# A change to a kernel

A Trainium2 kernel in Tile. Each change is traced through the code before it is run; then its result is given, and at the end why.

## The inputs

The reference program's inputs, by name, type and shape:

~~~text
x: float32 [4, 1024, 1024]
fside_BxSxS_0: float32 [4, 1024, 1024]
cond_512: float32 [4, 256]
L0_cond_w: float32 [1024]
L0_cond_u: float32 [1024]
L0_ffn_weight: float32 [1024, 1024]
L0_ffn_bias: float32 [1024]
~~~

## The kernel

This version passes the check below.

~~~python
from contextlib import ExitStack
import math
import concourse.bass as bass
import concourse.tile as tile
from concourse import mybir
from concourse.masks import make_identity
from concourse._compat import with_exitstack
F32 = mybir.dt.float32
F32R = mybir.dt.float32r
AF = mybir.ActivationFunctionType
ALU = mybir.AluOpType
AX = mybir.AxisListType
E30 = math.exp(30.0)
G_MIN = 2.0**-40
F32_MAX = 3.4028234663852886e38
@with_exitstack
def kernel_body(
    ctx: ExitStack,
    tc: tile.TileContext,
    x: bass.AP,
    kv: bass.AP,
    time_emb: bass.AP,
    w: bass.AP,
    u: bass.AP,
    weight: bass.AP,
    bias: bass.AP,
    out: bass.AP,
):
    nc = tc.nc
    P = 128
    B, T, C = x.shape
    TD = time_emb.shape[1]
    NT = T // P
    NC = C // P
    H = 512
    NH = T // H
    PER = H // P
    const = ctx.enter_context(tc.tile_pool(name="const", bufs=1))
    gpool = ctx.enter_context(tc.tile_pool(name="gpool", bufs=3 * NC))
    rows = ctx.enter_context(tc.tile_pool(name="rows", bufs=2))
    gate_rows = ctx.enter_context(tc.tile_pool(name="gate_rows", bufs=3))
    resid = ctx.enter_context(tc.tile_pool(name="resid", bufs=2))
    work = ctx.enter_context(tc.tile_pool(name="work", bufs=2))
    eu_pool = ctx.enter_context(tc.tile_pool(name="eu_pool", bufs=3))
    own = ctx.enter_context(tc.tile_pool(name="own", bufs=2))
    den_pool = ctx.enter_context(tc.tile_pool(name="den_pool", bufs=3))
    num_pool = ctx.enter_context(tc.tile_pool(name="num_pool", bufs=3))
    ps_c = ctx.enter_context(tc.tile_pool(name="ps_c", bufs=1, space=bass.MemoryType.PSUM))
    ps_k = ctx.enter_context(tc.tile_pool(name="ps_k", bufs=1, space=bass.MemoryType.PSUM))
    ps_g = ctx.enter_context(tc.tile_pool(name="ps_g", bufs=1, space=bass.MemoryType.PSUM))
    ps_o = ctx.enter_context(tc.tile_pool(name="ps_o", bufs=2, space=bass.MemoryType.PSUM))
    ps_t = ctx.enter_context(tc.tile_pool(name="ps_t", bufs=1, space=bass.MemoryType.PSUM))
    k_rows = {}
    sg_rows = {}
    x_res = {}
    x_pairs = {}
    k_ps = {}
    sg_ps = {}
    dens = {}
    nums = {}
    eus = {}
    euks = {}
    gated = {}
    inits = {}
    prods = {}
    z_sb = {}
    turned = {}
    w_rows = {}
    def log_exp_tables():
        nc.scalar.preload_act_table_set("natural_log_exp_and_others")
    def column_block(t, g):
        b, cc = divmod(g, NC)
        return t[b, :, cc * P : (cc + 1) * P].rearrange("(n p) c -> p n c", p=P)
    def load_k(g):
        t = rows.tile([P, NT, P], F32, tag="k_rows", name=f"k_rows_{g}")
        nc.sync.dma_start(out=t, in_=column_block(kv, g))
        k_rows[g] = t
    def load_gate(g):
        t = gate_rows.tile([P, NT, P], F32, tag="sg_rows", name=f"sg_rows_{g}")
        nc.sync.dma_start(out=t, in_=column_block(x, g))
        sg_rows[g] = t
    def act_gate(g):
        nc.scalar.activation(sg_rows[g], sg_rows[g], AF.Sigmoid)
    def group(q):
        b, r = divmod(q, NH * NC)
        h, oc = divmod(r, NC)
        return b, h, oc
    def pair_of(t, q):
        b, h, oc = group(q)
        return t[b, h * H : (h + 1) * H, oc * P : (oc + 2) * P].rearrange(
            "(n p) c -> p n c", p=P
        )
    def hold(q, t):
        x_pairs[q] = t
        x_res[q], x_res[q + 1] = t[:, :, :P], t[:, :, P:]
    def stage(q):
        t = resid.tile([P, PER, 2 * P], F32, tag="x_res", name=f"staged_{q}")
        hold(q, t)
    def store(q):
        nc.sync.dma_start(out=pair_of(out, q), in_=x_pairs[q])
    def add_x(b, n):
        rows = slice(n * P, (n + 1) * P)
        nc.gpsimd.dma_start(
            out=out[b, rows, :], in_=x[b, rows, :], accum_op=ALU.add, max_dma_last_dim=8192
        )
    def column(tag, *shape):
        return const.tile([P, *shape], F32, tag=tag, name=tag)
    ident = column("ident", P)
    make_identity(nc, ident)
    setup = own.tile([P, T], F32, tag="euk", name="setup")
    wub_rows = setup[: 3 * NC, :P]
    ones = setup[:B, P : 2 * P]
    emb = setup[:B, 2 * P : 2 * P + TD]
    tf_col = const.tile([B, 1], F32, tag="tf_col", name="tf_col")
    tf_diag = const.tile([B, B], F32, tag="tf_diag", name="tf_diag")
    wub = column("wub", 3, NC)
    bias_col = wub[:, 2, :]
    half = column("half", B)
    neg_s = column("neg_s", B)
    ew = column("ew", NC)
    dec0 = column("dec0", NC)
    decay = column("decay", B, NC)
    gain = column("gain", B, NC)
    inv_g = column("inv_g", B, NC)
    ln_g = column("ln_g", B, NC)
    u_g = column("u_g", B, NC)
    top = column("top", B, NC)
    floor = column("floor", B, NC)
    bank = ps_c.tile([P, H], F32, tag="bank", name="bank")
    decay_ps = bank[:, : B * NC].rearrange("p (b n) -> p b n", n=NC)
    edge = column("edge", B, NC)
    def scalars_of_batches():
        nc.vector.memset(ones, 1.0)
        nc.vector.tensor_reduce(tf_col, emb, AX.X, ALU.add)
        nc.scalar.activation(tf_col, tf_col, AF.Sigmoid)
        log_exp_tables()
        nc.vector.tensor_scalar(tf_diag, ident[:B, :B], tf_col, None, ALU.mult)
        tf = ps_t.tile([P, B], F32, tag="turned", name="tf")
        nc.tensor.matmul(tf, ones, tf_diag, start=True, stop=True)
        return tf
    def scalars_of_channels():
        wub_ps = ps_g.tile([P, T], F32, tag="sgT", name="wub_ps")
        nc.tensor.transpose(wub_ps[:, : 3 * NC], wub_rows, ident[: 3 * NC, : 3 * NC])
        nc.vector.tensor_copy(wub, wub_ps[:, : 3 * NC].rearrange("p (i n) -> p i n", n=NC))
        nc.scalar.activation(ew, wub[:, 0, :], AF.Exp)
        nc.scalar.activation(dec0, ew, AF.Exp, scale=-1.0)
    def over_batches(t):
        return t.unsqueeze(1).to_broadcast([P, B, NC])
    def scalars_of_both(tf):
        nc.vector.tensor_scalar(half, tf, 0.5, 0.5, ALU.mult, ALU.add)
        nc.vector.tensor_mul(
            decay, over_batches(dec0), half.unsqueeze(2).to_broadcast([P, B, NC])
        )
        nc.vector.tensor_scalar(gain, decay, -1.0, 1.0, ALU.mult, ALU.add)
        nc.vector.scalar_tensor_tensor(gain, decay, 1.0, gain, ALU.add, ALU.mult)
        nc.vector.tensor_scalar(gain, gain, G_MIN, None, ALU.max)
        nc.scalar.activation(ln_g, gain, AF.Ln)
        nc.vector.tensor_copy(decay_ps, decay)
        nc.vector.reciprocal(inv_g, gain)
        nc.vector.tensor_sub(u_g, over_batches(wub[:, 1, :]), ln_g)
        nc.vector.tensor_scalar(top, inv_g, E30, None, ALU.mult)
        nc.vector.tensor_mul(edge, decay, inv_g)
    def scalars_needed_late(tf):
        nc.vector.tensor_scalar(floor, inv_g, 1e-8, None, ALU.mult)
        nc.vector.tensor_scalar(neg_s, tf, -0.2, -0.8, ALU.mult, ALU.add)
        nc.vector.tensor_scalar(neg_s, neg_s, 1.0 / C, None, ALU.mult)
    wT = const.tile([P, NC, C], F32R, tag="wT", name="wT")
    alpha = const.tile([P, NC], F32, tag="alpha", name="alpha")
    out_scale = column("out_scale", B, NC)
    shift = const.tile([P, 1], F32, tag="shift", name="shift")
    def load_weight(oc):
        wr = resid.tile([P, C], F32, tag="x_res", name=f"w_rows_{oc}")
        nc.sync.dma_start(out=wr, in_=weight[oc * P : (oc + 1) * P, :])
        w_rows[oc] = wr
    def prepare_weight(oc):
        wr = w_rows[oc]
        for h in range(NC // PER):
            tr = ps_o.tile([P, PER, P], F32, tag="po", name=f"wtr_{oc}_{h}")
            for j in range(PER):
                ic = h * PER + j
                nc.tensor.transpose(tr[:, j, :], wr[:, ic * P : (ic + 1) * P], ident)
            nc.scalar.activation(
                wT[:, h * PER : (h + 1) * PER, oc * P : (oc + 1) * P],
                tr,
                AF.Sign,
                scale=2.0**100,
                bias=shift,
            )
        nc.scalar.activation(wr, wr, AF.Abs, accum_out=alpha[:, oc : oc + 1])
    def out_scales():
        for b in range(B):
            nc.scalar.activation(
                out_scale[:, b, :], alpha, AF.Copy, scale=neg_s[:, b : b + 1]
            )
    def pe_transpose_k(g):
        kT = ps_k.tile([P, T], F32, tag="kT", name=f"kT_{g}")
        for s in range(NT):
            nc.tensor.transpose(kT[:, s * P : (s + 1) * P], k_rows[g][:, s, :], ident)
        k_ps[g] = kT
    def pe_transpose_gate(g):
        t = ps_g.tile([P, T], F32, tag="sgT", name=f"sgT_{g}")
        for s in range(NT):
            nc.tensor.transpose(t[:, s * P : (s + 1) * P], sg_rows[g][:, s, :], ident)
        sg_ps[g] = t
    def act_exponentials(g):
        b, cc = divmod(g, NC)
        den = den_pool.tile([P, T], F32, tag="den", name=f"den_{g}")
        nc.scalar.activation(den, k_ps[g], AF.Exp)
        dens[g] = den
    def act_own_exponentials(g):
        b, cc = divmod(g, NC)
        eu = eu_pool.tile([P, T], F32, tag="eu", name=f"eu_{g}")
        nc.scalar.activation(eu, k_ps[g], AF.Exp, bias=u_g[:, b, cc : cc + 1])
        eus[g] = eu
    def pool_clamp(g):
        nc.gpsimd.tensor_scalar(dens[g], dens[g], E30, 0.0, ALU.min, ALU.max)
    def dve_numerator_terms(g):
        num = num_pool.tile([P, T], F32, tag="num", name=f"num_{g}")
        nc.vector.scalar_tensor_tensor(num, dens[g], E30, k_ps[g], ALU.min, ALU.mult)
        nums[g] = num
    def dve_own_terms(g):
        b, cc = divmod(g, NC)
        euk = own.tile([P, T], F32, tag="euk", name=f"euk_{g}")
        nc.vector.scalar_tensor_tensor(
            euk, eus[g], top[:, b, cc : cc + 1], k_ps[g], ALU.min, ALU.mult
        )
        euks[g] = euk
    def decay_row(g):
        b, cc = divmod(g, NC)
        return decay_ps[:, b, cc : cc + 1].to_broadcast([P, T])
    def forward(g, t):
        nc.vector.tensor_tensor_scan(t, decay_row(g), t, 0.0, ALU.mult, ALU.add)
    def act_edge(g, t, which):
        b, cc = divmod(g, NC)
        init = work.tile([P, 1], F32, tag=which, name=f"{which}_{g}")
        nc.scalar.activation(
            init, t[:, T - 1 :], AF.Copy, scale=edge[:, b, cc : cc + 1]
        )
        inits[g, which] = init
    def backward(g, t, which):
        back = t[:, ::-1]
        nc.vector.tensor_tensor_scan(
            back, decay_row(g), back, inits[g, which], ALU.mult, ALU.add
        )
    def dma_own_numerator(g):
        nc.gpsimd.dma_start(out=nums[g], in_=euks[g], accum_op=ALU.add)
    def dve_denominator(g, ts=slice(0, T)):
        b, cc = divmod(g, NC)
        nc.vector.scalar_tensor_tensor(
            dens[g][:, ts], eus[g][:, ts], top[:, b, cc : cc + 1], dens[g][:, ts],
            ALU.min, ALU.add,
        )
    def floor_den(g, ts=slice(0, T), engine=nc.gpsimd):
        b, cc = divmod(g, NC)
        engine.tensor_scalar(
            dens[g][:, ts], dens[g][:, ts], F32_MAX, floor[:, b, cc : cc + 1],
            ALU.min, ALU.max,
        )
    def act_log(g, ts=slice(0, T)):
        b, cc = divmod(g, NC)
        nc.scalar.activation(
            eus[g][:, ts], dens[g][:, ts], AF.Ln, scale=gain[:, b, cc : cc + 1]
        )
    def act_reciprocal(g, ts=slice(0, T)):
        b, cc = divmod(g, NC)
        rec = eus[g][:, ts]
        nc.scalar.activation(
            rec, rec, AF.Exp, scale=-1.0, bias=ln_g[:, b, cc : cc + 1]
        )
    def den_product(g, ts=slice(0, T), engine=nc.gpsimd):
        engine.tensor_mul(dens[g][:, ts], dens[g][:, ts], eus[g][:, ts])
    def num_product(g, ts=slice(0, T), engine=nc.gpsimd):
        engine.tensor_mul(nums[g][:, ts], nums[g][:, ts], eus[g][:, ts])
    def dve_newton_gate(g, ts=slice(0, T)):
        den = dens[g][:, ts]
        nc.vector.scalar_tensor_tensor(
            den, den, -2.0, sg_ps[g][:, ts], ALU.add, ALU.mult
        )
    def gated_product(g, ts=slice(0, T), engine=nc.gpsimd):
        engine.tensor_mul(nums[g][:, ts], dens[g][:, ts], nums[g][:, ts])
    def act_hi(g, h):
        t = gpool.tile([P, 2, H], F32R, tag="gated", name=f"gated_{g}_{h}")
        nc.scalar.copy(t[:, 0, :], nums[g][:, h * H : (h + 1) * H])
        gated[divmod(g, NC) + (h,)] = t
    def lo_part(g, h, engine=nc.gpsimd):
        t = gated[divmod(g, NC) + (h,)]
        engine.tensor_sub(
            t[:, 1, :], nums[g][:, h * H : (h + 1) * H], t[:, 0, :].bitcast(F32)
        )
    def pe_product(q, blocks):
        b, h, oc = group(q)
        if q not in prods:
            prods[q] = ps_o.tile([P, H], F32, tag="po", name=f"po_{q}")
        for cc in blocks:
            for i in range(2):
                nc.tensor.matmul(
                    prods[q],
                    wT[:, cc, oc * P : (oc + 1) * P],
                    gated[b, cc, h][:, i, :],
                    start=(cc == 0 and i == 0),
                    stop=(cc == NC - 1 and i == 1),
                )
    def act_scale(q):
        b, h, oc = group(q)
        one = slice(oc, oc + 1)
        z = work.tile([P, H], F32, tag="z", name=f"z_{q}")
        nc.scalar.activation(
            z, prods[q], AF.Identity, scale=out_scale[:, b, one], bias=bias_col[:, one]
        )
        z_sb[q] = z
    def pe_turn(q):
        t = ps_t.tile([P, PER, P], F32, tag="turned", name=f"turned_{q}")
        for s in range(PER):
            nc.tensor.transpose(t[:, s, :], z_sb[q][:, s * P : (s + 1) * P], ident)
        turned[q] = t
    wide = {}
    x_rows = {}
    last = B - 1
    def load_x_rows(n, pool, tag):
        t = pool.tile([P, C], F32, tag=tag, name=f"x_rows_{n}")
        nc.sync.dma_start(out=t, in_=x[last, n * P : (n + 1) * P, :])
        x_rows[n] = t
    def pe_spread(column_of, bank, part):
        for j in range(PER):
            oc = part * PER + j
            nc.tensor.matmul(
                bank[:, j * P : (j + 1) * P],
                column_of(oc).to_broadcast([P, P]),
                ident,
                start=True,
                stop=True,
            )
    def pe_wide_product(n, part, blocks):
        h, s = divmod(n, PER)
        for cc in blocks:
            for i in range(2):
                nc.tensor.matmul(
                    wide[n, part],
                    gated[last, cc, h][:, i, s * P : (s + 1) * P],
                    wT[:, cc, part * H : (part + 1) * H],
                    start=(cc == 0 and i == 0),
                    stop=(cc == NC - 1 and i == 1),
                )
    def dve_add_bias(n):
        nc.vector.tensor_add(x_rows[n], x_rows[n], bias_rows)
    def leave_wide(n, part):
        cols = slice(part * H, (part + 1) * H)
        t = work.tile([P, H], F32, tag="z", name=f"wide_{n}_{part}")
        nc.vector.tensor_mul(t, wide[n, part], alpha_rows[:, cols])
        nc.vector.tensor_add(x_rows[n][:, cols], x_rows[n][:, cols], t)
        nc.sync.dma_start(
            out=out[last, n * P : (n + 1) * P, cols], in_=x_rows[n][:, cols]
        )
    def act_leave(q):
        if q % 2 == 0:
            stage(q)
        nc.scalar.copy(x_res[q], turned[q])
        if q % 2 == 1:
            store(q - 1)
    steps = B * NC
    lag = NC + 1
    front, back = range(NC // 2), range(NC // 2, NC)
    def groups_of(g):
        return [2 * (g - lag), 2 * (g - lag) + 1] if g >= lag else []
    adds = {g: [] for g in range(steps + 1)}
    for b in range(B - 1):
        for n in range(NT):
            adds[min((b + 1) * NC + NC - 1 + n, steps)].append((b, n))
    with tc.manual_schedule():
        load_k(0)
        nc.sync.dma_start(out=emb, in_=time_emb)
        for i, v in enumerate((w, u, bias)):
            nc.sync.dma_start(
                out=wub_rows[i * NC : (i + 1) * NC, :],
                in_=v.rearrange("(n c) -> n c", c=P),
            )
        load_k(1)
        load_gate(0)
        load_gate(1)
        load_weight(0)
        nc.vector.memset(shift, 2.0**-60)
        tf = scalars_of_batches()
        scalars_of_channels()
        pe_transpose_k(0)
        act_exponentials(0)
        scalars_of_both(tf)
        act_own_exponentials(0)
        dve_numerator_terms(0)
        leaving = []
        for g in range(steps):
            b, cc = divmod(g, NC)
            now = groups_of(g)
            if g + 2 < steps:
                load_k(g + 2)
                load_gate(g + 2)
            if g + 1 < NC:
                load_weight(g + 1)
            if g == NC:
                out_scales()
            if g > 0:
                dve_denominator(g - 1)
                dma_own_numerator(g - 1)
            for i in adds[g]:
                add_x(*i)
            if g > 1:
                act_hi(g - 2, 0)
                act_hi(g - 2, 1)
            for q in leaving:
                act_scale(q)
            if leaving:
                pe_turn(leaving[0])
            if g > 0:
                floor_den(g - 1)
            pool_clamp(g)
            if g > 1:
                lo_part(g - 2, 0)
                lo_part(g - 2, 1)
            forward(g, nums[g])
            if adds[g]:
                act_edge(g, nums[g], "edge_num")
            if g > 0:
                act_log(g - 1)
            if not adds[g]:
                act_edge(g, nums[g], "edge_num")
            if g > 0:
                act_reciprocal(g - 1)
                den_product(g - 1)
                num_product(g - 1)
            dve_own_terms(g)
            if leaving:
                act_leave(leaving[0])
            if b == 0:
                prepare_weight(cc)
            if now:
                pe_product(now[0], front)
            if g + 1 < steps:
                pe_transpose_k(g + 1)
                act_exponentials(g + 1)
                act_own_exponentials(g + 1)
            if now:
                pe_product(now[0], back)
            if leaving[1:]:
                pe_turn(leaving[1])
            if g == 0:
                scalars_needed_late(tf)
            backward(g, nums[g], "edge_num")
            forward(g, dens[g])
            gates = (g + 1, g + 2) if cc % 2 == 1 and g + 1 < steps else ()
            act_edge(g, dens[g], "edge_den")
            if leaving[1:]:
                act_leave(leaving[1])
            if g == steps - 1:
                dma_own_numerator(g)
            if g > 0:
                dve_newton_gate(g - 1)
                gated_product(g - 1)
            if g == 0:
                gates = (0, 1)
            for i in gates:
                act_gate(i)
            if gates:
                log_exp_tables()
            if now[1:]:
                pe_product(now[1], front)
            pe_transpose_gate(g)
            if now[1:]:
                pe_product(now[1], back)
            backward(g, dens[g], "edge_den")
            if g + 1 < steps:
                dve_numerator_terms(g + 1)
            leaving = now
        g = steps - 1
        for n in range(2):
            load_x_rows(n, rows, "k_rows")
        bias_rows = own.tile([P, C], F32, tag="euk", name="bias_rows")
        nc.sync.dma_start(out=bias_rows, in_=bias.unsqueeze(0).to_broadcast([P, C]))
        for n in range(2, 5):
            load_x_rows(n, gate_rows, "sg_rows")
        halves = [slice(h * H, (h + 1) * H) for h in range(NH)]
        for ts in halves:
            dve_denominator(g, ts)
        now = groups_of(steps)
        act_scale(leaving[0])
        pe_product(now[0], range(NC))
        act_scale(leaving[1])
        for h in range(NH):
            act_hi(g - 1, h)
        for ts in halves:
            floor_den(g, ts, nc.vector)
            act_log(g, ts)
        for ts in halves:
            act_reciprocal(g, ts)
        pe_turn(leaving[0])
        act_leave(leaving[0])
        for h in range(NH):
            lo_part(g - 1, h, nc.vector)
        pe_turn(leaving[1])
        act_leave(leaving[1])
        pe_product(now[1], range(NC))
        act_scale(now[0])
        act_scale(now[1])
        alpha_rows = den_pool.tile([P, C], F32, tag="den", name="alpha_rows")
        early = ps_k.tile([P, 2, H], F32, tag="kT", name="early_k")
        for part in range(2):
            pe_spread(
                lambda oc: out_scale[:, last, oc : oc + 1], early[:, part, :], part
            )
        nc.scalar.copy(alpha_rows, early.rearrange("p i h -> p (i h)"))
        wide[0, 0] = bank
        pe_wide_product(0, 0, range(NC - 1))
        pe_turn(now[0])
        act_leave(now[0])
        early = ps_k.tile([P, 2, H], F32, tag="kT", name="early_k2")
        for part in range(2):
            wide[1, part] = early[:, part, :]
        wide[0, 1] = ps_o.tile([P, H], F32, tag="po", name="early_o")
        pe_wide_product(0, 1, range(NC - 1))
        for n in range(4):
            dve_add_bias(n)
        for h, ts in enumerate(halves):
            den_product(g, ts, nc.vector)
            num_product(g, ts, nc.vector)
            dve_newton_gate(g, ts)
            gated_product(g, ts, nc.vector)
            act_hi(g, h)
        pe_turn(now[1])
        act_leave(now[1])
        for part in range(2):
            pe_wide_product(1, part, range(NC - 1))
        wide[2, 0] = ps_o.tile([P, H], F32, tag="po", name="early_o2")
        pe_wide_product(2, 0, range(NC - 1))
        wide[2, 1] = ps_t.tile([P, H], F32, tag="turned", name="early_t")
        pe_wide_product(2, 1, range(NC - 1))
        for h in range(NH):
            lo_part(g, h, nc.vector)
        early = ps_g.tile([P, 2, H], F32, tag="sgT", name="early_g")
        for part in range(2):
            wide[3, part] = early[:, part, :]
        for i in adds[steps]:
            add_x(*i)
        for n in range(5, NT):
            load_x_rows(n, eu_pool, "eu")
        waiting = [(n, part) for n in range(3) for part in range(2)]
        for i in waiting:
            pe_wide_product(*i, range(NC - 1, NC))
            leave_wide(*i)
        for n in range(3, NT):
            for part in range(2):
                if n > 3:
                    wide[n, part] = ps_o.tile([P, H], F32, tag="po", name=f"po_{n}_{part}")
                pe_wide_product(n, part, range(NC))
                if n > 4 and part == 0:
                    dve_add_bias(n)
                leave_wide(n, part)
            if n == 3:
                dve_add_bias(4)
_INS = [
    'x', 'fside_BxSxS_0', 'cond_512', 'L0_cond_w', 'L0_cond_u', 'L0_ffn_weight', 'L0_ffn_bias'
]
_OUTS = [((4, 1024, 1024), 'float32')]
def kernel(**inputs):
    import numpy as _np
    import concourse.bacc as _bacc
    import concourse.tile as _tile
    from concourse import mybir as _mybir
    from concourse.bass_utils import run_bass_kernel_spmd as _run
    nc = _bacc.Bacc("TRN2", target_bir_lowering=False, num_devices=1)
    arrays, args = {}, []
    for name in _INS:
        a = _np.ascontiguousarray(inputs[name])
        arrays[f"in_{name}_dram"] = a
        args.append(nc.dram_tensor(f"in_{name}_dram", a.shape, _mybir.dt.from_np(a.dtype), kind="ExternalInput").ap())
    for i, (shape, dtype) in enumerate(_OUTS):
        dt = _mybir.dt.from_np(_np.dtype(dtype))
        args.append(nc.dram_tensor(f"out_{i}_dram", shape, dt, kind="ExternalOutput").ap())
    with _tile.TileContext(nc) as tc:
        kernel_body(tc, *args)
    r = _run(nc, [arrays], core_ids=[0])
    got = tuple(r.results[0][f"out_{i}_dram"] for i in range(len(_OUTS)))
    return got[0]
~~~

## The check

Each version is built for the chip and then run in the instruction-level simulator with its race detector on. The run must end, and the outputs must be finite and agree with the reference within bounds. A version can fail by a data race, a semaphore race, a deadlock, NaN or inf, wrong values, a read of memory that it has not written, or a refusal by the build. The simulator fills memory that was never written with NaN and refuses most reads of bytes that still belong to an earlier tile. Tile gives a tile its slot at its first write; tiles of one tag take their slots in the order in which the code first writes them, while other ready work may be reordered; a deadlock over slots is found when the kernel is built. The race detector takes semaphore waits and drains, with what follows from them, as order. Queue order serves between TensorE's matmuls and transposes, except in the row-tile case below; on another engine it does not order a compute instruction's write after an earlier compute instruction's read, whatever the distance. It also counts as data races, when nothing orders them, two engines on one PSUM bank and 32-partition quadrant, reads included; two matmuls from different row tiles of one tiling mode into one bank and quadrant; and two Pool instructions in which different Q7 cores both read or both write the same 16 partitions, the cores being counted from each operand's start partition. A wait on an engine's compute instruction covers its earlier compute instructions. Most reads of SBUF or PSUM bytes last written under another tensor's name are refused, padding included.

## Change 1, to the kernel above

~~~diff
--- before.py
+++ after.py
@@ -343,14 +343,19 @@
                 )
     def dve_add_bias(n):
         nc.vector.tensor_add(x_rows[n], x_rows[n], bias_rows)
+    def columns(part):
+        return slice(part * H, (part + 1) * H)
     def leave_wide(n, part):
-        cols = slice(part * H, (part + 1) * H)
         t = work.tile([P, H], F32, tag="z", name=f"wide_{n}_{part}")
-        nc.vector.tensor_mul(t, wide[n, part], alpha_rows[:, cols])
-        nc.vector.tensor_add(x_rows[n][:, cols], x_rows[n][:, cols], t)
-        nc.sync.dma_start(
-            out=out[last, n * P : (n + 1) * P, cols], in_=x_rows[n][:, cols]
-        )
+        nc.vector.tensor_mul(t, wide[n, part], alpha_rows[:, columns(part)])
+        xs = x_rows[n][:, columns(part)]
+        nc.vector.tensor_add(xs, xs, t)
+    def store_wide(n, part):
+        rows = out[last, n * P : (n + 1) * P, columns(part)]
+        nc.sync.dma_start(out=rows, in_=x_rows[n][:, columns(part)])
+    def finish_wide(n):
+        dve_add_bias(n)
+        nc.sync.dma_start(out=out[last, n * P : (n + 1) * P, :], in_=x_rows[n])
     def act_leave(q):
         if q % 2 == 0:
             stage(q)
@@ -360,8 +365,15 @@
     steps = B * NC
     lag = NC + 1
     front, back = range(NC // 2), range(NC // 2, NC)
-    def groups_of(g):
-        return [2 * (g - lag), 2 * (g - lag) + 1] if g >= lag else []
+    parts = {g: [[] for _ in range(5)] for g in range(steps)}
+    for g in range(lag, steps - NC + 1):
+        q = 2 * (g - lag)
+        parts[g][:4] = [(q, front)], [(q, back)], [(q + 1, front)], [(q + 1, back)]
+    q = 2 * NH * NC
+    pieces = [(i, part) for i in range(q, q + NH * NC) for part in (front, back)]
+    for i, piece in enumerate(pieces):
+        g, part = divmod(i + 4, 5)
+        parts[steps - NC + g][part] = [piece]
     adds = {g: [] for g in range(steps + 1)}
     for b in range(B - 1):
         for n in range(NT):
@@ -386,10 +398,26 @@
         scalars_of_both(tf)
         act_own_exponentials(0)
         dve_numerator_terms(0)
-        leaving = []
+        ready, scaled, leaving = [], [], []
+        def product(pieces):
+            for q, blocks in pieces:
+                pe_product(q, blocks)
+                if blocks == back:
+                    ready.append(q)
+        def scale():
+            while ready:
+                scaled.append(ready.pop(0))
+                act_scale(scaled[-1])
+        def turn():
+            if scaled:
+                leaving.append(scaled.pop(0))
+                pe_turn(leaving[-1])
+        def leave():
+            if leaving:
+                act_leave(leaving.pop(0))
         for g in range(steps):
             b, cc = divmod(g, NC)
-            now = groups_of(g)
+            final = g == steps - 1
             if g + 2 < steps:
                 load_k(g + 2)
                 load_gate(g + 2)
@@ -397,6 +425,11 @@
                 load_weight(g + 1)
             if g == NC:
                 out_scales()
+            if final:
+                for n in range(2):
+                    load_x_rows(n, rows, "k_rows")
+                for n in range(2, 4):
+                    load_x_rows(n, gate_rows, "sg_rows")
             if g > 0:
                 dve_denominator(g - 1)
                 dma_own_numerator(g - 1)
@@ -405,155 +438,133 @@
             if g > 1:
                 act_hi(g - 2, 0)
                 act_hi(g - 2, 1)
-            for q in leaving:
-                act_scale(q)
-            if leaving:
-                pe_turn(leaving[0])
+            scale()
+            product(parts[g][0])
+            turn()
             if g > 0:
                 floor_den(g - 1)
+                act_log(g - 1)
             pool_clamp(g)
             if g > 1:
                 lo_part(g - 2, 0)
                 lo_part(g - 2, 1)
             forward(g, nums[g])
-            if adds[g]:
-                act_edge(g, nums[g], "edge_num")
-            if g > 0:
-                act_log(g - 1)
-            if not adds[g]:
-                act_edge(g, nums[g], "edge_num")
+            act_edge(g, nums[g], "edge_num")
             if g > 0:
                 act_reciprocal(g - 1)
                 den_product(g - 1)
-                num_product(g - 1)
             dve_own_terms(g)
-            if leaving:
-                act_leave(leaving[0])
+            leave()
             if b == 0:
                 prepare_weight(cc)
-            if now:
-                pe_product(now[0], front)
-            if g + 1 < steps:
+            if not final:
                 pe_transpose_k(g + 1)
                 act_exponentials(g + 1)
                 act_own_exponentials(g + 1)
-            if now:
-                pe_product(now[0], back)
-            if leaving[1:]:
-                pe_turn(leaving[1])
+            scale()
+            product(parts[g][1])
+            turn()
+            if final:
+                alpha_rows = den_pool.tile([P, C], F32, tag="den", name="alpha_rows")
+                for part in range(2):
+                    spread = ps_o.tile([P, H], F32, tag="po", name=f"spread_{part}")
+                    pe_spread(
+                        lambda oc: out_scale[:, last, oc : oc + 1], spread, part
+                    )
+                    nc.scalar.copy(alpha_rows[:, part * H : (part + 1) * H], spread)
+                early = ps_k.tile([P, 2, H], F32, tag="kT", name="early_k")
+                for part in range(2):
+                    wide[0, part] = early[:, part, :]
+                pe_wide_product(0, 0, range(NC - 2))
             if g == 0:
                 scalars_needed_late(tf)
             backward(g, nums[g], "edge_num")
-            forward(g, dens[g])
-            gates = (g + 1, g + 2) if cc % 2 == 1 and g + 1 < steps else ()
-            act_edge(g, dens[g], "edge_den")
-            if leaving[1:]:
-                act_leave(leaving[1])
-            if g == steps - 1:
+            if final:
                 dma_own_numerator(g)
             if g > 0:
+                num_product(g - 1)
+            forward(g, dens[g])
+            act_edge(g, dens[g], "edge_den")
+            leave()
+            scale()
+            product(parts[g][2])
+            if g > 0:
                 dve_newton_gate(g - 1)
+            if g > 0 and not final:
                 gated_product(g - 1)
+            gates = (g + 1, g + 2) if cc % 2 == 1 and not final else ()
             if g == 0:
                 gates = (0, 1)
             for i in gates:
                 act_gate(i)
             if gates:
                 log_exp_tables()
-            if now[1:]:
-                pe_product(now[1], front)
             pe_transpose_gate(g)
-            if now[1:]:
-                pe_product(now[1], back)
+            product(parts[g][3])
+            turn()
+            product(parts[g][4])
+            if final:
+                pe_wide_product(0, 1, range(NC - 2))
+            leave()
             backward(g, dens[g], "edge_den")
-            if g + 1 < steps:
+            if not final:
                 dve_numerator_terms(g + 1)
-            leaving = now
         g = steps - 1
-        for n in range(2):
-            load_x_rows(n, rows, "k_rows")
         bias_rows = own.tile([P, C], F32, tag="euk", name="bias_rows")
         nc.sync.dma_start(out=bias_rows, in_=bias.unsqueeze(0).to_broadcast([P, C]))
-        for n in range(2, 5):
-            load_x_rows(n, gate_rows, "sg_rows")
+        load_x_rows(4, gate_rows, "sg_rows")
         halves = [slice(h * H, (h + 1) * H) for h in range(NH)]
+        for i in adds[steps]:
+            add_x(*i)
+        for part in range(2):
+            wide[1, part] = ps_o.tile([P, H], F32, tag="po", name=f"early_o_{part}")
+            pe_wide_product(1, part, range(NC - 2))
+        wide[2, 0] = ps_t.tile([P, H], F32, tag="turned", name="early_t")
+        pe_wide_product(2, 0, range(NC - 2))
+        wide[2, 1] = bank
+        pe_wide_product(2, 1, range(NC - 2))
         for ts in halves:
             dve_denominator(g, ts)
-        now = groups_of(steps)
-        act_scale(leaving[0])
-        pe_product(now[0], range(NC))
-        act_scale(leaving[1])
-        for h in range(NH):
-            act_hi(g - 1, h)
         for ts in halves:
             floor_den(g, ts, nc.vector)
             act_log(g, ts)
         for ts in halves:
             act_reciprocal(g, ts)
-        pe_turn(leaving[0])
-        act_leave(leaving[0])
+        gated_product(g - 1, engine=nc.vector)
         for h in range(NH):
-            lo_part(g - 1, h, nc.vector)
-        pe_turn(leaving[1])
-        act_leave(leaving[1])
-        pe_product(now[1], range(NC))
-        act_scale(now[0])
-        act_scale(now[1])
-        alpha_rows = den_pool.tile([P, C], F32, tag="den", name="alpha_rows")
-        early = ps_k.tile([P, 2, H], F32, tag="kT", name="early_k")
-        for part in range(2):
-            pe_spread(
-                lambda oc: out_scale[:, last, oc : oc + 1], early[:, part, :], part
-            )
-        nc.scalar.copy(alpha_rows, early.rearrange("p i h -> p (i h)"))
-        wide[0, 0] = bank
-        pe_wide_product(0, 0, range(NC - 1))
-        pe_turn(now[0])
-        act_leave(now[0])
-        early = ps_k.tile([P, 2, H], F32, tag="kT", name="early_k2")
-        for part in range(2):
-            wide[1, part] = early[:, part, :]
-        wide[0, 1] = ps_o.tile([P, H], F32, tag="po", name="early_o")
-        pe_wide_product(0, 1, range(NC - 1))
-        for n in range(4):
-            dve_add_bias(n)
+            act_hi(g - 1, h)
         for h, ts in enumerate(halves):
             den_product(g, ts, nc.vector)
             num_product(g, ts, nc.vector)
             dve_newton_gate(g, ts)
             gated_product(g, ts, nc.vector)
             act_hi(g, h)
-        pe_turn(now[1])
-        act_leave(now[1])
-        for part in range(2):
-            pe_wide_product(1, part, range(NC - 1))
-        wide[2, 0] = ps_o.tile([P, H], F32, tag="po", name="early_o2")
-        pe_wide_product(2, 0, range(NC - 1))
-        wide[2, 1] = ps_t.tile([P, H], F32, tag="turned", name="early_t")
-        pe_wide_product(2, 1, range(NC - 1))
-        for h in range(NH):
+            lo_part(g - 1, h, nc.vector)
             lo_part(g, h, nc.vector)
+        for n in range(5, NT):
+            load_x_rows(n, eu_pool, "eu")
+        waiting = [(n, part) for n in range(3) for part in range(2)]
+        for cc in (NC - 2, NC - 1):
+            for i in waiting:
+                pe_wide_product(*i, [cc])
+        for i in waiting:
+            leave_wide(*i)
         early = ps_g.tile([P, 2, H], F32, tag="sgT", name="early_g")
         for part in range(2):
             wide[3, part] = early[:, part, :]
-        for i in adds[steps]:
-            add_x(*i)
-        for n in range(5, NT):
-            load_x_rows(n, eu_pool, "eu")
-        waiting = [(n, part) for n in range(3) for part in range(2)]
-        for i in waiting:
-            pe_wide_product(*i, range(NC - 1, NC))
-            leave_wide(*i)
-        for n in range(3, NT):
+            pe_wide_product(3, part, range(NC))
+        for n in range(3):
+            finish_wide(n)
+        for part in range(2):
+            leave_wide(3, part)
+        finish_wide(3)
+        for n in range(4, NT):
+            dve_add_bias(n)
             for part in range(2):
-                if n > 3:
-                    wide[n, part] = ps_o.tile([P, H], F32, tag="po", name=f"po_{n}_{part}")
+                wide[n, part] = ps_o.tile([P, H], F32, tag="po", name=f"po_{n}_{part}")
                 pe_wide_product(n, part, range(NC))
-                if n > 4 and part == 0:
-                    dve_add_bias(n)
                 leave_wide(n, part)
-            if n == 3:
-                dve_add_bias(4)
+                store_wide(n, part)
 _INS = [
     'x', 'fside_BxSxS_0', 'cond_512', 'L0_cond_w', 'L0_cond_u', 'L0_ffn_weight', 'L0_ffn_bias'
 ]
~~~

### Trace

1. Constants: B=4, NT=NC=8, H=512, NH=2, PER=4, steps=32, lag=9. The hunks, in order:
- Helpers: `columns`, `store_wide` and `finish_wide` are added, and `leave_wide` loses its store. Touches `x_rows`, tag `z`, `out[last]`.
- `groups_of` is replaced by the table `parts`, five places per step. Touches `prods` (tag `po`) and the reads of `gated`.
- Queues `ready`, `scaled`, `leaving` now drive `act_scale`, `pe_turn`, `act_leave` (tags `po`, `z`, `turned`, `x_res`).
- `final` loads `x_rows` 0-3 inside step 31 (tags `k_rows`, `sg_rows`).
- Loop body: `product(parts[g][0])` stands above `lo_part(g - 2, ·)`; `act_log` and `num_product` move; step 31 gains `alpha_rows` (`den`), `spread` (`po`), `early_k` (`kT`).
- Tail: new homes for `wide`, `gated_product(g - 1)` deferred, products for cc 6 and 7 issued last, bias and stores reordered.

2. The table, by hand. The first loop covers g=9..24 with q=2(g-9), so groups 0..31 fill places 0-3. Then `q = 2 * NH * NC` = 32, and `pieces` has 32 entries for groups 32..47. `divmod(i + 4, 5)` gives:
- i=0: (0,4), so `parts[24][4]` = (32, front).
- i=1: (1,0), so `parts[25][0]` = (32, back).
- i=2..5: `parts[25][1..4]` = 33 front, 33 back, 34 front, 34 back.
- i=26..30: `parts[30]` = 45 front, 45 back, 46 front, 46 back, 47 front.
- i=31: (7,0), so `parts[31][0]` = (47, back).
All 48 groups get both halves, front first.

3. Is every `gated` tile whole when a product reads it? A tile has two writers. `act_hi` writes `t[:, 0, :]` and `lo_part` writes `t[:, 1, :]`. In step g both serve channel step g-2. The order in the new body is `act_hi(g - 2, 0)`, `act_hi(g - 2, 1)`, `scale()`, `product(parts[g][0])`, `turn()`, and only then `lo_part(g - 2, 0)`. So place 0 may use complete tiles up to channel step g-3, and places 1-4 up to g-2.
- g=9: place 0 is (0, front), cc 0..3, channel steps 0..3, long complete. Place 1 is (0, back), needing step 7 = g-2, and it stands below `lo_part`.
- g=17: (16, front) needs steps 8..11; (16, back) in place 1 needs step 15 = g-2, again below `lo_part`.
- g=24, place 4: (32, front) needs steps 16..19, complete.
- g=25, place 0: (32, back). `group(32)` is b=2, h=0, oc=0. `back` is cc 4..7, so it needs `gated[2, 7, 0]`, channel step 23 = g-2.

4. Following g=25. `act_hi(23, 0)` creates `gated_23_0` and writes plane 0, so the dictionary key exists and the tile has its slot. `pe_product(32, back)` loops `for i in range(2)` with moving operand `gated[b, cc, h][:, i, :]`. At cc=7, i=1, the `stop` matmul reads plane 1, 2 KiB per partition. `lo_part(23, 0)` is traced after that matmul, so it is a later write, not a producer the matmul waits on. No other line writes plane 1 under the name `gated_23_0`. This is tile number 46, counting from 0, in a pool of `3 * NC` = 24 slots, and up to 22 tiles are live at once (step 5). The plane therefore holds an earlier `gated` tile's bytes if the slot is reused, or was never written. The read is of bytes this tile does not own, on every schedule. Later place-0 pieces (35 front, 37 back, and so on) read batch 2 tiles that are complete by then.

5. Could slots deadlock at build first? Tag `gated`: at the top of g=20 batch 1 holds 16 tiles and batch 2 holds 6, total 22. At g=24 it is 8 + 14 = 22. At g=27 it is 16 + 4 = 20, and (39, back) at `parts[27][4]` frees batch 2's h=0 tiles. The peak stays under 24.

6. Tags `po` (2 slots), `z` (2), `turned` (1):
- g=9: 0 front, 0 back, scale 0, 1 front, 1 back, turn 0, leave 0.
- g=10: scale 1, 2 front, turn 1, leave 1, 2 back, scale 2, and so on.
- g=24: 32 front opens while 31 is unscaled and 30 is scaled, two `po` tiles live.
- g=25: scale 31, 32 back, turn and leave 31, scale 32, 33 front, turn and leave 32, 33 back, 34 front, 34 back. Live `po` tiles are 33 and 34.
- g=26: scale 33 and 34 (two `z`), 35 front, turn and leave 33, turn and leave 34, scale 35, turn and leave 35.
- g=31: scale 46, 47 back, turn and leave 46, scale 47, turn 47, both `spread` tiles after that scale, leave 47.
A `leave()` lies between any two turns, and the queues end empty. Each slot's releasing instruction is traced before the write that needs the slot.

7. Do the accumulating DMAs follow the stores? For b=0, `add_x` row n runs at g=15+n. Group 7 leaves at g=13 and group 15 at g=17, ahead of row 0 (15) and row 4 (19). For b=2, row 0 runs at g=31, and group 39 left at g=28. Rows 1..7 come in the tail, after 47 left.

8. Tiles taken in step 31. `k_rows_31` was transposed at g=30, so both `k_rows` slots are free. `sg_rows` 29 and 30 are consumed, so `x_rows` 2 and 3 fit beside `sg_rows_31`; row 4 is loaded after `pe_transpose_gate(31)`. `alpha_rows` takes the third `den` slot, freed by `gated_product(29)` at g=30. `early_k` follows `dve_own_terms(31)`, the last reader of `kT_31`. `pe_wide_product(0, 0, range(NC - 2))` needs step 29, whose `lo_part` is above it. `nc.scalar.copy` from PSUM `spread` into SBUF is legal for ScalarE.

9. Moved arithmetic. `num_product(g - 1)` still follows `dma_own_numerator(g - 1)` and `act_reciprocal(g - 1)` and precedes `gated_product`. `act_log` still follows `floor_den`. `gated_product(30)` runs in the tail after `dve_newton_gate(30)` and before `act_hi(30, h)`.

10. Tail. `wide[2, 1] = bank` is written after the last scan that reads `decay_ps`, `backward(31, dens[31])`. Its first matmul has `start=True`, and the Trainium skill, "PSUM — Partial Sum Buffer", states that such a matmul clears the written-bits of its whole bank. Each of the six waiting accumulators fills one 2 KiB bank of its own, so no group clears another's bits. The cc=6 and cc=7 products follow all four `lo_part` calls. Rows 0-3 get the bias once in `finish_wide`, rows 4-7 once in `dve_add_bias(n)`, and every row is stored. The `po_4` tiles come after `leave_wide(1, ·)` frees both slots.

11. Weighing. Steps 5 to 10 found no slot cycle, no illegal operand and no unordered access in the printed lines. Step 4 found one certain fault: at g=25 the last matmul of group 32 reads plane 1 of `gated_23_0` before `lo_part(23, 0)` writes it. Wrong values or NaN would only come downstream of that read. The forecast is that the build succeeds and the simulator refuses this read of bytes still belonging to an earlier tile.

Verdict before the run: it reads memory that it has not written, or goes out of bounds (chance of passing: 2 in 100).

### Result

The version read memory that it had not written, or went out of bounds.

~~~text
RuntimeError: Attempt to read data for sbuf tensor gated_23_0_2523 (id: 337) accessed memory that's potentially conflicting with
  - gated_14_0_1539 (line 282, id: 220)
~~~

## Trying a fix

Step 4 found this fault: `gated_23_0` is the tile whose plane 1 the `stop` matmul of group 32 reads at g=25, and `gated_14_0` is the earlier tile whose bytes lie there. Place 0 must stand below `lo_part(g - 2, 0)` in the trace, which keeps the table `parts` as designed.

~~~diff
--- before.py
+++ after.py
@@ -440,5 +440,4 @@
                 act_hi(g - 2, 1)
             scale()
-            product(parts[g][0])
             turn()
             if g > 0:
@@ -449,4 +448,5 @@
                 lo_part(g - 2, 0)
                 lo_part(g - 2, 1)
+            product(parts[g][0])
             forward(g, nums[g])
             act_edge(g, nums[g], "edge_num")
~~~

Every place now stands below both `lo_part` calls, so group 32 waits for plane 1 of `gated_23_0`. `turn()` uses only groups scaled before it, so passing it changes no queue contents. The product still follows `scale()` and precedes the next `scale()`: `po` stays at two live tiles and `gated` at 22 or fewer in the loop, 24 in the tail. A second fault in the reordered tail, hidden so far, is the main risk; the recount shows none. Chance of passing: 87 in 100.

The patched version passed the check.

The run confirms that group 32 now reads a whole tile; the patched version was not run on a chip. The patch cures the fault. "Place 0 must stand below" is too strong: only `(32, back)` needs it. The other entries give up their place ahead of `turn()` on the TensorE queue. The forecast's "24 in the tail" is false: with group 47 done, only batch 3's 16 `gated` tiles are live.

## Why change 1 failed

A product may read a two-plane `gated` tile only below the tile's second writer in the trace, because a read waits only for writes traced before it. The table put `(32, back)` in `parts[25][0]`, between `act_hi` and `lo_part`. In the passing kernel every `pe_product` of the loop stood below `lo_part`.

By the code a chip would be harmed too (not run): group 32 would add the earlier tile's low plane in place of its own.

The trace in hindsight. The forecast of the trace was right. Steps 3 and 4 decided it: they set the bound g-3 for place 0 and found the one entry that breaks it. The message settles the doubt in step 4, "if the slot is reused, or was never written": the slot was reused. The build went through, as steps 5 and 6 expected. The trace named no second fault, and the pass of the patched version agrees with steps 7 to 10. The patch swaps a pair in each of four rows of the listing in step 6: the first turn of the step now comes before the place-0 product. These are turn 1 and 2 front at g=10, turn 31 and 32 back at g=25, turn 33 and 35 front at g=26, and turn 46 and 47 back at g=31.

To carry over. When a schedule table moves a consumer above the second writer of a tile that is written in two parts, work out for every entry in that place the newest tile it reads, above all where the table's pattern changes. Check that the writer of each part that the consumer reads is traced before the read.
